# A change to a kernel

A Trainium2 kernel in raw Bass. Each change is traced through the code before it is run; then its result is given, and at the end why.

## The inputs

From the reference program:

~~~python
kernel_name = 'mk_xattn_ffn_d4_seqx_r8_1363f0'
~~~

The reference program's inputs, by name, type and shape:

~~~text
x: float32 [16, 128, 256]
ctx_2048: float32 [16, 128, 256]
mask_1xSxS2_ff0: float32 [1, 128, 128]
mask_BxS2_ff1: float32 [16, 128]
L0_xattn_Wq: float32 [256, 2048]
L0_xattn_bq: float32 [2048]
L0_xattn_Wk: float32 [256, 512]
L0_xattn_bk: float32 [512]
L0_xattn_Wv: float32 [256, 512]
L0_xattn_bv: float32 [512]
L0_xattn_Wo: float32 [2048, 256]
L0_xattn_qn_w: float32 [128]
L0_xattn_kn_w: float32 [128]
L0_ffn_w_gate: float32 [256, 1024]
L0_ffn_w_up: float32 [256, 1024]
L0_ffn_w_down: float32 [1024, 256]
L1_xattn_Wq: float32 [256, 256]
L1_xattn_bq: float32 [256]
L1_xattn_Wk: float32 [256, 256]
L1_xattn_bk: float32 [256]
L1_xattn_Wv: float32 [256, 256]
L1_xattn_bv: float32 [256]
L1_xattn_Wqf: float32 [64, 16]
L1_xattn_Wkf: float32 [64, 16]
L1_xattn_Wo: float32 [256, 256]
L1_xattn_bo: float32 [256]
L1_ffn_wg_router: float32 [32, 256]
L1_ffn_w_gate: float32 [32, 256, 176]
L1_ffn_w_up: float32 [32, 256, 176]
L1_ffn_w_down: float32 [32, 176, 256]
L1_ffn_ws_gate: float32 [256, 352]
L1_ffn_ws_up: float32 [256, 352]
L1_ffn_ws_down: float32 [352, 256]
L2_xattn_wq: float32 [256, 256]
L2_xattn_bq: float32 [256]
L2_xattn_wkv: float32 [512, 256]
L2_xattn_bkv: float32 [512]
L2_xattn_wp: float32 [256, 256]
L2_xattn_bp: float32 [256]
L2_ffn_w_gating: float32 [2, 256, 1024]
L2_ffn_w_linear: float32 [1024, 256]
L3_xattn_Wq: float32 [512, 256]
L3_xattn_Wk: float32 [256, 64]
L3_xattn_Wv: float32 [256, 64]
L3_xattn_Wsk: float32 [256, 64]
L3_xattn_Wsv: float32 [256, 64]
L3_xattn_Wo: float32 [256, 256]
L3_ffn_gate_w: float32 [1024, 256]
L3_ffn_gate_b: float32 [1024]
L3_ffn_val_w: float32 [1024, 256]
L3_ffn_val_b: float32 [1024]
L3_ffn_out_w: float32 [256, 1024]
L3_ffn_out_b: float32 [256]
~~~

## The kernel

This version passes the check below. Parts that the changes do not touch are left out, as marked.

~~~python
import concourse.bass as bass
from concourse import mybir
from contextlib import ExitStack
F32 = mybir.dt.float32
BF16 = mybir.dt.bfloat16
FP8 = mybir.dt.float8e4
I32 = mybir.dt.int32
U32 = mybir.dt.uint32
ALU = mybir.AluOpType
ACT = mybir.ActivationFunctionType
AX = mybir.AxisListType
B, S, H = 16, 128, 256
P = 128
T = B * S
HC = H // P
# ... lines 16 to 34 left out
class Signal:
    def __init__(self, ctx, nc, name, per=1, credit=0):
        self.sem = ctx.enter_context(nc.semaphore(name))
# ... lines 38 to 40 left out
    def at(self, t, k=0):
        value = t * self.per + (self.credit + k + 1)
        assert not isinstance(value, int) or value > 0
        return value
def tile_cols(t, width, count=1):
    return bass.ds(t * width, width * count)
def layernorm(nc, mem, name, keep=False, loads=None):
    ctx = Stage(nc)
    with ctx:
        def sb(what, shape, dt=F32):
            return ctx.enter_context(nc.sbuf_tensor(f"{name}_{what}", shape, dt))
        mean, diff, var, rstd, shift = (sb(w, [P, B]) for w in ("mean", "diff", "var", "rstd", "shift"))
        xn = sb("xn", [P, 4, H])
        turned = [ctx.enter_context(nc.psum_tensor(f"{name}_turned{j}", [P, H], F32)) for j in range(4)]
        step = Signal(ctx, nc, f"{name}_step")
# ... lines 56 to 61 left out
        with nc.Block() as block:
# ... lines 63 to 101 left out
            def _(act):
                act.sem_inc(moved.sem, 4)
                with act.Fori(0, B // 4) as t:
                    for j in range(4):
# ... lines 106 to 112 stand in the diff
    ctx = Stage(nc)
    with ctx:
        def sb(what, shape, dt=F32):
            return ctx.enter_context(nc.sbuf_tensor(f"ga_{what}", shape, dt))
        def bank(what):
            return ctx.enter_context(nc.psum_tensor(f"ga_{what}", [P, 512], F32))
        def signal(what, per=1, credit=0):
            return Signal(ctx, nc, f"ga_{what}", 2 * per, credit)
        w = mem.ga
        xt, ct = sb("xt", [P, 2, HC, P]), sb("ct", [P, 2, HC, P])
# ... lines 123 to 136 left out
        proj = [bank(f"proj{j}") for j in range(2)]
# ... lines 138 to 144 stand in the diff
        unit_slot = {0: 3, 1: 4, 3: 5, 4: 6, 5: 7, 7: 8}
        row_turned, row_moved = Signal(ctx, nc, "ga_row_turned"), Signal(ctx, nc, "ga_row_moved")
        row_stat = Signal(ctx, nc, "ga_row_stat")
        staged = signal("staged", 2)
# ... lines 149 to 173 left out
        stat = signal("stat", 1)
        ready = signal("ready")
        LAST = 2 * NKV - 1
        K_FIRST, Q_FIRST, V_FIRST = 1, 2, 3
        def number(n, last=False):
            b, g = divmod(n, NKV)
            return 6 * b + 3 + g if g < NKV - 1 else 6 * (b + 1) + (0 if last else 2)
        def number_in(t, n, last=False):
# ... lines 182 to 192 left out
        with nc.Block() as block:
# ... lines 194 to 198 left out
            def _(pool):
# ... lines 200 to 221 left out
                def slot(t, n, first, last):
                    b, g = divmod(n, NKV)
                    opening = isinstance(t, int) and t == 0
                    if g == 0 and not last:
                        if opening:
                            pool.wait_ge(row_moved.sem, row_moved.at(unit_of[b + 1]))
                        stage(t, b + 1)
                    if not first:
# ... lines 230 to 235 stand in the diff
                        root_q(t, n + 1)
                    if opening and n == LAST:
                        pool.wait_ge(row_moved.sem, row_moved.at(len(units) - 1))
# ... lines 239 to 241 left out
                pool.wait_ge(row_moved.sem, row_moved.at(0))
# ... lines 243 to 374 left out
            def _(dve):
# ... lines 376 to 449 left out
                def slot(t, n, first, last):
# ... lines 451 to 474 left out
# ... lines 475 to 480 stand in the diff
                dve.wait_ge(mem.bk_loaded.sem, 16)
                bias(0, K_FIRST, k_tok[:, :], w.bk[:, :])
# ... lines 483 to 488 left out
                dve.tensor_tensor(weight[:, :], w.qn[:, :], w.kn[:, :], ALU.mult).then_inc(ready.sem, 1)
# ... lines 490 to 500 left out
            def _(act):
# ... lines 502 to 572 left out
                act.wait_ge(ready.sem, 1)
                move_k(0, 0)
                move_rows(2)
# ... lines 576 to 582 stand in the diff
    ctx = Stage(nc)
    with ctx:
        def sb(what, shape, dt=F32):
            return ctx.enter_context(nc.sbuf_tensor(f"sf_{what}", shape, dt))
        def bank(what):
            return ctx.enter_context(nc.psum_tensor(f"sf_{what}", [P, 512], F32))
        def signal(what, per=1, credit=0):
            return Signal(ctx, nc, f"sf_{what}", per, credit)
        w = mem.sf
        xt = sb("xt", [P, HC, P])
# ... lines 593 to 600 left out
        ht = sb("ht", [P, I // P, P])
# ... lines 602 to 609 stand in the diff
        sized = signal("sized", 2)
# ... lines 611 to 613 left out
        turn = signal("turn", 2, 2)
# ... lines 615 to 617 left out
        stat = signal("stat")
# ... lines 619 to 634 stand in the diff
                        for out, weight in ((gate, w.wg), (up, w.wu)):
                            for c in range(HC):
                                last = pe.matmul(out[n][:, :], xt[:, c, :], weight[:, c, n * N2:(n + 1) * N2], start=(c == 0), stop=(c == HC - 1))
                        last.then_inc(gated.sem, 1)
                def turn_down(t):
                    pe.wait_ge(sparse.sem, sparse.at(t))
                    for n in range(2):
# ... lines 642 to 645 left out
                        last.then_inc(turn.sem, 1)
                    pe.wait_ge(added.sem, added.at(t, -1))
                    for n in range(2):
                        pe.wait_ge(moved.sem, moved.at(t, n))
# ... lines 650 to 659 stand in the diff
                act.sem_inc(silued.sem, 2)
                act.sem_inc(moved.sem, 2)
                def silu(t, n):
                    act.wait_ge(gated.sem, gated.at(t, n))
                    act.wait_ge(multiplied.sem, multiplied.at(t, n - 2))
                    act.activation(act_g[:, n * N2:(n + 1) * N2], gate[n][:, :], ACT.Silu).then_inc(silued.sem, 1)
                def sizes(t, n):
                    act.wait_ge(multiplied.sem, multiplied.at(t, n))
                    if n == 0:
                        act.wait_ge(sparse.sem, sparse.at(t, -1))
                    act.activation(size[:, n * N2:(n + 1) * N2], h[:, n * N2:(n + 1) * N2], ACT.Abs).then_inc(sized.sem, 1)
                def move(t):
                    act.wait_ge(downed.sem, downed.at(t, -1))
# ... lines 673 to 688 stand in the diff
                dve.sem_inc(multiplied.sem, 2)
# ... lines 690 to 694 left out
                def multiply(t):
                    dve.wait_ge(sparse.sem, sparse.at(t, -1))
                    for n in range(2):
                        dve.wait_ge(silued.sem, silued.at(t, n))
                        dve.tensor_tensor(h[:, n * N2:(n + 1) * N2], act_g[:, n * N2:(n + 1) * N2], up[n][:, :], ALU.mult).then_inc(multiplied.sem, 1)
                def sparsify(t):
# ... lines 701 to 715 left out
                    dve.wait_ge(turn.sem, turn.at(t, -1))
# ... lines 717 to 722 left out
                def update(t):
                    dve.wait_ge(downed.sem, downed.at(t))
                    row = mem.x_tile(t)
# ... lines 726 to 737 stand in the diff
CAP_TILES = CAP // P
# ... lines 739 to 748 left out
GROUP = 4
GROUPS = B // GROUP
# ... lines 751 to 760 left out
        self.tensor, self.at = tensor, 0
    def take(self, shape, dt=F32):
# ... lines 763 to 767 left out
    def shaped(self, shape, dt=F32):
# ... lines 769 to 776 left out
class Router:
    def __init__(self, nc, ctx, mem, arena):
        def sb(what, shape, dt=F32):
            return arena.shaped(shape, dt)
        def signal(what):
            return Signal(ctx, nc, f"mr_{what}")
        self.mem = mem
        self.mean, self.diff, self.var, self.rstd, self.shift = (sb(x, [P, B]) for x in ("mean", "diff", "var", "rstd", "shift"))
        self.top_of, self.total = sb("top_of", [P, B]), sb("total", [P, B])
        self.prob, self.slot = sb("prob", [P, B, NE]), sb("slot", [P, B, NE])
        self.top, self.index = sb("top", [P, B, 8]), sb("index", [P, B, 8], U32)
        self.lane, self.row = sb("lane", [P, NE]), sb("row", [P, 1])
        self.chosen, self.product = sb("chosen", [P, TOPK, GROUP, NE], BF16), sb("product", [P, TOPK, GROUP, NE])
        self.picks, self.before = sb("picks", [P, B, NE], BF16), sb("before", [P, B + 1, NE], BF16)
# ... lines 791 to 802 left out
        self.ready = signal("ready")
        self.step = signal("step")
        self.var_ready, self.rooted = signal("var_ready"), signal("rooted")
        self.scaled = signal("scaled")
        self.turned, self.moved = signal("turned"), signal("moved")
# ... lines 808 to 810 left out
        self.done = 0
# ... lines 812 to 831 left out
        mean, diff, var = self.mean[:, cols], self.diff[:, cols], self.var[:, cols]
# ... lines 833 to 838 left out
    def root(self, pool, g):
        a, b = g * GROUP, (g + 1) * GROUP
        pool.wait_ge(self.var_ready.sem, self.var_ready.at(g))
        pool.tensor_tensor(self.rstd[:, a:b], self.var[:, a:b], self.mem.half[:, 0:GROUP], ALU.pow).then_inc(self.rooted.sem, 1)
    def shifts(self, dve, g):
        a, b = g * GROUP, (g + 1) * GROUP
        dve.wait_ge(self.rooted.sem, self.rooted.at(g))
        self.then(dve, dve.scalar_tensor_tensor(self.shift[:, a:b], self.mean[:, a:b], -0.5, self.rstd[:, a:b], ALU.mult, ALU.mult))
# ... lines 847 to 860 left out
    def move(self, act, n):
        act.wait_ge(self.turned.sem, self.turned.at(n))
        act.activation(self.mem.xnt[:, :, n * 2 * P:(n + 1) * 2 * P].rearrange("p c (i s) -> p i c s", i=2),
                       self.pairs[:, :].rearrange("p (i c s) -> p i c s", i=2, c=HC), ACT.Copy).then_inc(self.moved.sem, 1)
# ... lines 865 to 916 left out
    def find_slots(self, dve, g):
# ... lines 918 to 928 left out
        top = self.group(self.top, g)[:, :, 0:TOPK]
# ... lines 930 to 946 left out
    def own(self, dve):
# ... lines 948 to 962 left out
        dve.tensor_scalar(self.both[:, 1, :], self.mem.ident[:, :], self.base[:, 0:1], None, ALU.mult).then_inc(self.owned.sem, 1)
# ... lines 964 to 966 left out
    def make_list(self, dve):
# ... lines 968 to 973 left out
        self.did(dve.tensor_scalar(self.place[:, :], self.owner_i[:, :], RING - 1, None, ALU.bitwise_and))
# ... lines 975 to 981 stand in the diff
    D1 = D + 1
    FC = NH * F // P
    G = GROUPS
    ctx = Stage(nc)
    with ctx:
        def sb(what, shape, dt=F32):
            return ctx.enter_context(nc.sbuf_tensor(f"la_{what}", shape, dt))
        def bank(what):
            return ctx.enter_context(nc.psum_tensor(f"la_{what}", [P, 512], F32))
        def signal(what):
            return Signal(ctx, nc, f"la_{what}")
# ... lines 993 to 1002 left out
        mixed_t = sb("mixed_t", [P, HC, P])
        proj = [bank(f"proj{j}") for j in range(2)]
        feat = proj
        value, pair, mix, turned = bank("value"), bank("pair"), bank("mix"), bank("turned")
        router.pairs, router.scores = bank("route"), bank("scores")
        NP = 2 * HC + FC
        ready, staged = signal("ready"), signal("staged")
        projected, moved = signal("projected"), signal("moved")
        featured, masked = signal("featured"), signal("masked")
        valued, v_moved = signal("valued"), signal("v_moved")
        paired, kv_moved = signal("paired"), signal("kv_moved")
        mixed_s, z_step, normed = signal("mixed"), signal("z_step"), signal("normed")
# ... lines 1015 to 1020 stand in the diff
        with nc.Block() as block:
            @block.sync
            def _(sp):
                sp.dma_start(mem.moe.wr[:, :, :], mem.moe.wr_source).then_inc(route_loaded.sem, 16)
                sp.wait_ge(route_loaded.sem, 16)
            @block.gpsimd
            def _(pool):
                pool.wait_ge(mem.slots_zeroed.sem, 16 * mem.zero_loads)
                pool.memset(v[:, :, :], 1.0).then_inc(ready.sem, 1)
                pool.memset(own[:, :, :, :], 0.0).then_inc(ready.sem, 1)
                pool.wait_ge(ready.sem, 2)
# ... lines 1032 to 1037 stand in the diff
                    if t % TG == 1 and t // TG < G - 2:
                        router.root(pool, t // TG + 1)
                    router.scatter(pool, t)
                router.root(pool, G - 1)
# ... lines 1042 to 1049 stand in the diff
                        behind(pe, masked, 2 * TG * t - 2 + n)
# ... lines 1051 to 1059 stand in the diff
                    if j == 0:
# ... lines 1061 to 1065 left out
                def pair_up(t, j):
                    i = t * TG + j
                    pe.wait_ge(masked.sem, masked.at(2 * i + 1))
                    pe.wait_ge(v_moved.sem, v_moved.at(i))
# ... lines 1070 to 1080 left out
                def turn_mixed(t, j):
# ... lines 1082 to 1086 left out
                    last.then_inc(turn.sem, 1)
                def sum_up(t, j):
                    pe.wait_ge(t_moved.sem, t_moved.at(t * TG + j))
                    for c in range(HC):
                        last = pe.matmul(turned[:, H:2 * H], mixed_t[:, c, :], w.wo[:, c, :], start=(c == 0), stop=(c == HC - 1))
                    last.then_inc(summed.sem, 1)
# ... lines 1093 to 1098 stand in the diff
                        project(t, HC + m, [(w.wk[:, c, m * P:(m + 1) * P], mem.ctxt[:, c, cols]) for c in range(HC)])
                    for f in range(FC):
# ... lines 1101 to 1103 left out
                        if g >= 0 and f == 3:
# ... lines 1105 to 1110 stand in the diff
                        features_values(t, j)
                        if j >= 2:
                            sum_up(t, j - 2)
# ... lines 1114 to 1119 stand in the diff
# ... lines 1120 to 1122 left out
                    turn_mixed(t, TG - 1)
# ... lines 1124 to 1129 stand in the diff
                        act.wait_ge(projected.sem, projected.at(t * NP + n))
                        if n < 2 * HC:
                            out, bias = ((qt, w.bq), (kt, w.bk))[n // HC]
                            ins = act.activation(out[:, n % HC, :], proj[n % 2][:, :], ACT.Identity, bias=bias[:, n % HC:n % HC + 1])
# ... lines 1134 to 1136 left out
                        if g >= 0 and n == 2 * HC + 3:
                            router.move(act, 2 * g)
                        if g >= 0 and n == 2 * HC + 5:
                            router.move(act, 2 * g + 1)
# ... lines 1141 to 1154 stand in the diff
                    dve.wait_ge(valued.sem, valued.at(i))
                    dve.tensor_tensor(v[:, :, 0:D], value[:, 0:H].rearrange("p (h d) -> p h d", h=NH),
                                      w.bv[:, :].rearrange("p (h d) -> p h d", h=NH), ALU.add).then_inc(v_moved.sem, 1)
# ... lines 1158 to 1178 left out
                def update(t, j):
# ... lines 1180 to 1183 left out
                    dve.wait_ge(summed.sem, summed.at(i))
                    dve.tensor_tensor(row, row, turned[:, H:2 * H], ALU.add).then_inc(added.sem, 1)
                    dve.wait_ge(added.sem, added.at(i))
                    dve.bn_stats(mem.stats[:, i, :], row).then_inc(counted.sem, 1)
                for t in range(G):
                    g = t - 1
                    if g >= 0:
                        dve.wait_ge(counted.sem, counted.at(t * TG - 1))
                        router.variance(dve, g)
                        router.shifts(dve, g)
                        router.scale(dve, g)
# ... lines 1195 to 1216 left out
def moe(nc, mem, A, router, norm):
# ... lines 1218 to 1222 left out
    ctx = Stage(nc)
    with ctx:
        def sb(what, shape, dt=F32):
            return ctx.enter_context(nc.sbuf_tensor(f"moe_{what}", shape, dt))
        def bank(what):
            return ctx.enter_context(nc.psum_tensor(f"moe_{what}", [P, 512], F32))
        def shared(what, per=1, credit=0):
            return Signal(ctx, nc, f"md_{what}", per, credit)
        def signal(what, per=1, credit=0):
            return Signal(ctx, nc, f"me_{what}", per, credit)
# ... lines 1233 to 1259 left out
        xt = sb("xt", [P, 2, HC, P])
        act_e, h_e = sb("act_e", [P, 2, FE]), sb("h_e", [P, 2, EC * P])
        ht_e = sb("ht_e", [P, 2, EC, P])
        gate, up = ([bank(f"{x}{j}") for j in range(2)] for x in ("gate", "up"))
        turned, down, pairs, scores = bank("turned"), bank("down"), bank("pairs"), bank("scores")
        both, turned_x, turned_h, down_e = gate, up, turned, [down, pairs]
        second = places[:, 0:B * H].rearrange("p (t n) -> p t n", t=B)
        router.pairs, router.scores = pairs, scores
# ... lines 1268 to 1270 left out
        ready = shared("ready")
        gated = shared("gated")
        silued = shared("silued")
# ... lines 1274 to 1297 left out
        valued, v_moved = signal("valued"), signal("v_moved")
        read = [signal(f"read{g}") for g in range(GROUPS)]
        stat = signal("stat")
# ... lines 1301 to 1312 left out
        with nc.Block() as block:
# ... lines 1314 to 1511 left out
                def silu(u):
                    rows = P if u % KC < KC - 1 else REST
                    act.wait_ge(gated.sem, gated.at(u))
                    if u >= 2:
                        act.wait_ge(multiplied.sem, multiplied.at(u - 2))
                    act.activation(act_g[0:rows, u % 2, :], gate[u % 2][0:rows, :], ACT.Silu).then_inc(silued.sem, 1)
# ... lines 1518 to 1567 left out
            def _(dve):
                def multiply(u):
                    rows = P if u % KC < KC - 1 else REST
                    dve.wait_ge(silued.sem, silued.at(u))
                    if u >= KC + 1:
                        dve.wait_ge(downed.sem, downed.at((u - KC - 1) // KC * GROUP + GROUP - 1))
                    dve.tensor_tensor(ht[0:rows, u % (KC + 1), :], act_g[0:rows, u % 2, :], up[u % 2][0:rows, :], ALU.mult).then_inc(multiplied.sem, 1)
# ... lines 1575 to 1639 left out
                for t in range(B):
# ... lines 1641 to 1648 left out
                    dve.bn_stats(mem.stats[:, t, :], row).then_inc(stat.sem, 1)
                    if t % GROUP == GROUP - 1:
                        g = t // GROUP
                        dve.wait_ge(stat.sem, stat.at(t))
# ... lines 1653 to 1660 left out
ROUND = 1.5 * 2.0 ** 23
# ... lines 1662 to 1675 stand in the diff
        dve.wait_ge(self.step.sem, self.done)
    def variance(self, dve, a, b):
        stats = self.mem.stats[:, a:b, :]
        m, d, v = self.mean[:, a:b], self.diff[:, a:b], self.var[:, a:b]
# ... lines 1680 to 1685 left out
    def root(self, pool, n, a, b):
        pool.wait_ge(self.var_ready.sem, self.var_ready.at(n))
        pool.tensor_tensor(self.rstd[:, a:b], self.var[:, a:b], self.mem.half[:, 0:b - a], ALU.pow).then_inc(self.rooted.sem, 1)
    def shifts(self, dve, n, a, b):
        dve.wait_ge(self.rooted.sem, self.rooted.at(n))
        dve.scalar_tensor_tensor(self.shift[:, a:b], self.mean[:, a:b], -0.5, self.rstd[:, a:b], ALU.mult, ALU.mult).then_inc(self.shifted.sem, 1)
    def norm(self, act, t, n):
        act.wait_ge(self.shifted.sem, self.shifted.at(n))
        act.activation(self.rows(t // GROUP)[:, t % GROUP, :], self.mem.x[:, t, :], ACT.Identity,
                       bias=self.shift[:, t:t + 1], scale=self.rstd[:, t:t + 1]).then_inc(self.normed.sem, 1)
    def scales(self, dve, g):
        a, b = g * GROUP, (g + 1) * GROUP
        step = self.mem.x_step[:, a:b]
# ... lines 1699 to 1713 left out
        act.activation(row, row, ACT.Identity, bias=bias, scale=self.scale[:, t:t + 1]).then_inc(self.lifted.sem, 1)
# ... lines 1715 to 1723 left out
class QuantizedWeights:
    def __init__(self, nc, ctx, mem, name, pairs, loaded, arena, turned):
        def sb(what, shape, dt=F32):
            return ctx.enter_context(nc.sbuf_tensor(f"{name}_{what}", shape, dt))
        self.pairs, self.ident, self.loaded, self.turned = pairs, mem.ident, loaded, turned
        self.top, self.step_of, self.per = (sb(w, [P, len(pairs), HC]) for w in ("top", "step_of", "per"))
        self.shifted, self.rounded = (arena.take([P, len(pairs) * HC * H]).rearrange("p (i c n) -> p i c n", i=len(pairs), c=HC) for _ in range(2))
        self.step = Signal(ctx, nc, f"{name}_step")
        self.turn = Signal(ctx, nc, f"{name}_turn")
        self.moved = Signal(ctx, nc, f"{name}_moved")
    def vector(self, dve, i):
        step, top, step_of, per = self.step, self.top, self.step_of, self.per
# ... lines 1736 to 1738 left out
        source, _ = self.pairs[i]
# ... lines 1740 to 1760 left out
        _, target = self.pairs[i]
# ... lines 1762 to 1768 left out
    G = GROUPS
    LASTB = B - 1
    ctx = Stage(nc)
    with ctx:
        def sb(what, shape, dt=F32):
            return ctx.enter_context(nc.sbuf_tensor(f"qa_{what}", shape, dt))
        def bank(what):
            return ctx.enter_context(nc.psum_tensor(f"qa_{what}", [P, 512], F32))
        def signal(what):
            return Signal(ctx, nc, f"qa_{what}")
# ... lines 1779 to 1784 left out
        top, bias = sb("top", [P, U, UH]), sb("bias", [P, U, UH])
# ... lines 1786 to 1788 left out
        shifted, rounded = sb("shifted", [P, H]), sb("rounded", [P, H])
        ot = sb("ot", [P, HC, P])
        score = [bank(f"score{k}") for k in range(U)]
        turned = [bank(f"turned{j}") for j in range(2)]
        mix, od = bank("mix"), bank("od")
        query = [mix, od]
        ready = signal("ready")
# ... lines 1796 to 1799 left out
        turn, pt_moved, mixed_s, mt_moved, backed = signal("turn"), signal("pt_moved"), signal("mixed"), signal("mt_moved"), signal("backed")
        chain, turn_o, o_moved, downed = signal("chain"), signal("turn_o"), signal("o_moved"), signal("downed")
        biased, added = signal("biased"), signal("added")
        def behind(engine, sig, n):
            if n >= 0:
                engine.wait_ge(sig.sem, sig.at(n))
# ... lines 1806 to 1953 left out
                def move_mixed(t):
                    act.wait_ge(turn_o.sem, turn_o.at(t))
                    behind(act, downed, t - 1)
                    act.activation(ot[:, :, :].rearrange("p c n -> p (c n)"), od[:, 0:H], ACT.Copy).then_inc(o_moved.sem, 1)
# ... lines 1958 to 2058 left out
        self.small, self.half = (arena.take([P, 2 * self.WIDTH], FP8).rearrange("p (j n) -> p j n", j=2) for _ in range(2))
        self.over = arena.take([P, 2 * self.WIDTH], BF16).rearrange("p (j n) -> p j n", j=2)
        self.halved = Signal(ctx, nc, f"{name}_halved")
        self.step = Signal(ctx, nc, f"{name}_step", per=4)
# ... lines 2063 to 2066 left out
        source, _ = self.pieces[i]
# ... lines 2068 to 2071 left out
        step = self.step
        if i == 0:
            dve.wait_ge(self.loaded.sem, 16 * self.loads)
        source, target = self.pieces[i]
        small, half, over = self.small[:, i % 2, :], self.half[:, i % 2, :], self.over[:, i % 2, :]
# ... lines 2077 to 2090 left out
    TG = 4
    GT = TG * P
    G = B // TG
# ... lines 2094 to 2096 left out
    ctx = Stage(nc)
    with ctx:
        def sb(what, shape, dt=BF16):
            return ctx.enter_context(nc.sbuf_tensor(f"gf_{what}", shape, dt))
        def bank(what, banks=1):
            return ctx.enter_context(nc.psum_tensor(f"gf_{what}", [P, banks, 512], F32))
        def signal(what, per=1):
            return Signal(ctx, nc, f"gf_{what}", per)
# ... lines 2105 to 2109 left out
        square, cube, part, inner, root, tanh, more, gate, lin, prod, under = (
            sb(x, [P, 2, UC, GT]) for x in ("square", "cube", "part", "inner", "root", "tanh", "more", "gate", "lin", "prod", "under"))
        half = sb("half", [P, 2, UC, GT], FP8)
        small, over = sb("small", [P, 2, FC, GT], FP8), sb("over", [P, 2, FC, GT])
# ... lines 2114 to 2132 left out
        stat = signal("stat", TG)
# ... lines 2134 to 2314 left out
    TG = 4
    GT = TG * P
    NP = 4
    ctx = Stage(nc)
    with ctx:
        def sb(what, shape, dt=F32):
            return ctx.enter_context(nc.sbuf_tensor(f"wp_{what}", shape, dt))
        def bank(what):
            return ctx.enter_context(nc.psum_tensor(f"wp_{what}", [P, 512], F32))
        def signal(what, per=1, credit=0):
            return Signal(ctx, nc, f"wp_{what}", per, credit)
# ... lines 2326 to 2329 left out
        value = [bank(f"value{j}") for j in range(2)]
        zeros = sb("zeros", [W_CTX, WV])
        padded = signal("padded")
        staged = signal("staged", 2 * TG)
# ... lines 2334 to 2336 left out
        v_moved = signal("v_moved", TG, 2)
# ... lines 2338 to 2431 left out
    ctx = Stage(nc)
    with ctx:
        def sb(what, shape, dt=F32):
            return ctx.enter_context(nc.sbuf_tensor(f"wa_{what}", shape, dt))
        def bank(what):
            return ctx.enter_context(nc.psum_tensor(f"wa_{what}", [P, 512], F32))
        def signal(what, per=1, credit=0):
            return Signal(ctx, nc, f"wa_{what}", 2 * per, credit)
# ... lines 2440 to 2446 left out
        top = sb("top", [P, LOWS, QUAD])
# ... lines 2448 to 2453 left out
        turned = [bank(f"turned{j}") for j in range(2)]
# ... lines 2455 to 2464 left out
        turn = signal("turn", U, 2)
# ... lines 2466 to 2476 left out
        stat = signal("stat", 1)
# ... lines 2478 to 2620 left out
                def move_mixed(t, j, u):
                    act.wait_ge(mixed_s.sem, mixed_s.at(t, j * (U // 2) + 2 * u + 1))
                    act.wait_ge(backed.sem, backed.at(t, 2 * j + u - 2))
                    act.activation(mt[:, u, :], mix_t[:, :], ACT.Copy).then_inc(mt_moved.sem, 1)
# ... lines 2625 to 2755 left out
        def sb(what, shape, dt=F32):
            return ctx.enter_context(nc.sbuf_tensor(f"{name}_{what}", shape, dt))
# ... lines 2758 to 2760 left out
        self.up, self.down = sb("up", [P, M]), sb("down", [P, M])
# ... lines 2762 to 2764 left out
        self.step = Signal(ctx, nc, f"{name}_step")
        self.summed = Signal(ctx, nc, f"{name}_summed")
# ... lines 2767 to 2774 left out
        for i, (source, _, _) in enumerate(self.matrices):
            dve.tensor_reduce(self.sums[:, i:i + 1], source, AX.X, ALU.add, apply_absolute_value=True).then_inc(self.step.sem, 1)
    def means(self, dve):
        step, M = self.step, len(self.matrices)
        dve.wait_ge(self.summed.sem, 1)
        for i, (source, _, mean) in enumerate(self.matrices):
            dve.tensor_scalar(mean, self.total[:, i:i + 1], 1.0 / (P * source.shape[1]), 1e-5, ALU.mult, ALU.max).then_inc(step.sem, 1)
        dve.wait_ge(step.sem, 2 * M)
        for i, (_, _, mean) in enumerate(self.matrices):
# ... lines 2784 to 2787 left out
        step, M = self.step, len(self.matrices)
        source, target, _ = self.matrices[i]
# ... lines 2790 to 2797 left out
    ctx = Stage(nc)
    with ctx:
        def sb(what, shape, dt=F32):
            return ctx.enter_context(nc.sbuf_tensor(f"tf_{what}", shape, dt))
        def bank(what, dt=F32):
            return ctx.enter_context(nc.psum_tensor(f"tf_{what}", [P, 2048 // (2 if dt == BF16 else 4)], dt))
        def signal(what):
            return Signal(ctx, nc, f"tf_{what}")
        w = mem.tf
        scale_g, scale_v = sb("scale_g", [P, B]), sb("scale_v", [P, B])
        pre, gate, val, prod, shifted = (sb(x, [P, F]) for x in ("pre", "gate", "val", "prod", "shifted"))
# ... lines 2809 to 2814 left out
        turned, down, turned_in = bank("turned", BF16), bank("down"), bank("turned_in", BF16)
# ... lines 2816 to 2824 left out
        gated, valued = signal("gated"), signal("valued")
        pre_made, val_made, silued, multiplied = signal("pre"), signal("val"), signal("silued"), signal("multiplied")
        chain, per_made = signal("chain"), signal("per")
        lifted, rounded_s = signal("lifted"), signal("rounded")
        turn, moved, downed, added = signal("turn"), signal("moved"), signal("downed"), signal("added")
        def behind(engine, sig, n):
            if n >= 0:
                engine.wait_ge(sig.sem, sig.at(n))
# ... lines 2833 to 2883 left out
                def silu(n):
                    behind(act, multiplied, n - 1)
                    for h in range(2):
                        act.wait_ge(pre_made.sem, pre_made.at(2 * n + h))
                        act.activation(gate[:, h * HALF:(h + 1) * HALF], pre[:, h * HALF:(h + 1) * HALF], ACT.Silu).then_inc(silued.sem, 1)
# ... lines 2889 to 2894 left out
                def move(n):
                    act.wait_ge(turn.sem, turn.at(n))
                    behind(act, downed, n - 1)
                    act.activation(ht[:, :, :].rearrange("p c s -> p (c s)"), turned[:, :], ACT.Copy).then_inc(moved.sem, 1)
# ... lines 2899 to 2991 left out
    def x_tile(self, t):
        return self.tile(self.x, t)
# ... lines 2994 to 2996 left out
    def sb(name, shape, dt=F32):
        return scope.enter_context(nc.sbuf_tensor(name, shape, dt))
# ... lines 2999 to 3010 left out
    def sb(name, shape, dt=F32):
        return arena.shaped(shape, dt)
# ... lines 3013 to 3023 left out
        def sb(name, shape, dt=F32):
            return ctx.enter_context(nc.sbuf_tensor(f"wa_{name}", shape, dt))
# ... lines 3026 to 3034 left out
        def sb(name, shape, dt=F32):
            return ctx.enter_context(nc.sbuf_tensor(f"tf_{name}", shape, dt))
# ... lines 3037 to 3040 left out
def load_first(sp, mem, A):
# ... lines 3042 to 3067 left out
def fill_constants(pool, mem, zeros_set):
# ... lines 3069 to 3079 left out
def load_behind(sp, mem, A, zeros_set):
# ... lines 3081 to 3105 left out
def program(nc, A, out):
    ctx = ExitStack()
    mem = Memory()
    with ctx:
        def sb(name, shape, dt=F32, scope=ctx):
            return scope.enter_context(nc.sbuf_tensor(name, shape, dt))
# ... lines 3112 to 3120 left out
        mem.values = mem.early[:, 0:VALUES]
        mem.xn = mem.values[:, 0:B * XW].rearrange("p (t n) -> p t n", t=B)
# ... lines 3123 to 3128 stand in the diff
        mem.bk_loaded = Signal(ctx, nc, "bk_loaded")
# ... lines 3130 to 3137 left out
        mem.mixed = nc.dram_tensor("mixed", (T, H), F32, kind="Internal").ap()
# ... lines 3139 to 3141 left out
        zeros_set = Signal(ctx, nc, "zeros_set")
# ... lines 3143 to 3159 left out
        g.wg, g.wu = sb("sf_wg", [P, HC, 1024], F32, w0), sb("sf_wu", [P, HC, 1024], F32, w0)
# ... lines 3161 to 3177 stand in the diff
        fourth_rows = mem.early[:, VALUES:VALUES + B * H].rearrange("p (g t n) -> p g t n", g=GROUPS, t=GROUP)
        hold = lambda name, shape: sb(name, shape, F32, w1)
        fourth = RowsNorm(nc, route, "ln4", mem, hold, lambda g: fourth_rows[:, g, :, :], lambda g: fourth_rows[:, g, :, :], values=True)
# ... lines 3181 to 3213 left out
def host_layout(inputs):
# ... lines 3215 to 3243 left out
    gate, up = (a.pop(f"L1_ffn_w_{x}").reshape(NE, HC, P, FE) for x in ("gate", "up"))
    down = a.pop("L1_ffn_w_down")
# ... lines 3246 to 3263 left out
~~~

## The check

Each version is built for the chip and then run in the instruction-level simulator with its race detector on. The run must end, and the outputs must be finite and agree with the reference within bounds. A version can fail by a data race, a semaphore race, a deadlock, NaN or inf, wrong values, a read of memory that it has not written, or a refusal by the build. The simulator fills memory that was never written with NaN and refuses most reads of bytes that still belong to an earlier tile.

## Change 1, to the kernel above

~~~diff
--- before.py
+++ after.py
@@ -106,7 +106,7 @@
                         act.wait_ge(turn_done.sem, turn_done.at(t, j))
                         act.activation(mem.xnt[:, :, bass.ds((t * 4 + j) * P, P)],
                                        turned[j][:, :].rearrange("p (c s) -> p c s", c=HC), ACT.Copy).then_inc(moved.sem, 1)
-def gqa_attention(nc, mem, load_first, load_behind, fill):
+def gqa_attention(nc, mem, load_first, load_behind, fill, norm_next):
     NH, NKV, D = 16, 4, 128
     G = NH // NKV
     EPS = 1e-6
@@ -138,7 +138,7 @@
         turned, turned_p, mixed, summed = bank("turned"), bank("turned_p"), bank("mixed"), bank("summed")
         scored = [bank(f"scored{j}") for j in range(2)]
         xn, warm = sb("xn", [P, GROUP, H]), sb("warm", [P, 1])
-        first_norm = RowsNorm(nc, ctx, "ln0", mem, sb, lambda g: xn, None, values=False)
+        first_norm = RowsNorm(nc, ctx, "ln0", mem, sb, lambda g: xn, None, values=None)
         units = [(0,), (1,)] + [(t, t + 1) for t in range(2, B, 2)]
         unit_of = {t: u for u, tiles in enumerate(units) for t in tiles}
         unit_out = [turned_p[:, 0:H], turned_p[:, H:2 * H], mixed[:, :]] + [turned[:, :]] * 6
@@ -230,6 +230,8 @@
                         norm(t, n - 1)
                     if opening and n in (2, 4):
                         root_rows(1 + n // 2)
+                    if isinstance(t, int) and t == B // 2 - 1 and n in (1, 3, 5):
+                        norm_next.root(pool, n // 2, n // 2 * GROUP, (n // 2 + 1) * GROUP)
                     if g == 2 and not last:
                         root_k(t, b + 1)
                     if not (last and g == NKV - 1):
@@ -475,6 +477,12 @@
                     if early and n in (1, 3):
                         sums(2 + n // 2)
                         spread(2 + n // 2)
+                    if isinstance(t, int) and t == B // 2 - 1:
+                        if n in (0, 2, 4):
+                            dve.wait_ge(stat.sem, stat.at(t, -3))
+                            norm_next.variance(dve, n // 2 * GROUP, (n // 2 + 1) * GROUP)
+                        if n in (2, 4, 6):
+                            norm_next.shifts(dve, n // 2 - 1, (n // 2 - 1) * GROUP, n // 2 * GROUP)
                 sums(0)
                 spread(0)
                 shift_rows(0)
@@ -576,7 +584,7 @@
                 norm_rows(3)
                 passes(act, slot)
                 move_out(B // 2 - 1, LAST)
-def sparse_ffn(nc, mem):
+def sparse_ffn(nc, mem, norm, norm_next):
     I = 1024
     N2 = I // 2
     Q = I // 4
@@ -602,8 +610,10 @@
         gate = [bank(f"gate{j}") for j in range(2)]
         up = [bank(f"up{j}") for j in range(2)]
         turned = [bank(f"turned{j}") for j in range(2)]
-        down = bank("down")
-        staged = signal("staged")
+        down, row_t = bank("down"), bank("row_t")
+        xn, ahead = sb("xn", [P, H]), sb("ahead", [P, GROUP, H])
+        row_normed, row_turned, row_moved = signal("row_normed"), signal("row_turned"), signal("row_moved")
+        ahead_normed, ahead_turned, ahead_moved = signal("ahead_normed"), signal("ahead_turned"), signal("ahead_moved")
         gated = signal("gated", 2, 1)
         silued = signal("silued", 2, 2)
         multiplied = signal("multiplied", 2, 2)
@@ -619,16 +629,26 @@
         with nc.Block() as block:
             @block.gpsimd
             def _(pool):
-                with pool.Fori(0, B) as t:
-                    pool.wait_ge(gated.sem, gated.at(t, -1))
-                    pool.tensor_copy(xt[:, :, :], mem.xnt[:, :, bass.ds(t * P, P)]).then_inc(staged.sem, 1)
+                norm.root(pool, GROUPS - 1, B - GROUP, B)
+                norm_next.root(pool, 0, 0, B - GROUP)
             @block.tensor
             def _(pe):
                 for s, n in ((gated, 1), (turn, 2), (downed, 1)):
                     pe.sem_inc(s.sem, n)
                 pe.wait_ge(mem.sf_loaded.sem, 16 * mem.sf_loads)
+                def turn_row(t):
+                    pe.wait_ge(row_normed.sem, row_normed.at(t))
+                    for c in range(HC):
+                        last = pe.transpose(row_t[:, c * P:(c + 1) * P], xn[:, c * P:(c + 1) * P], mem.ident[:, :])
+                    last.then_inc(row_turned.sem, 1)
+                def turn_ahead(k, out):
+                    pe.wait_ge(ahead_normed.sem, ahead_normed.at(2 * k + 1))
+                    for c in range(HC):
+                        for i in range(2):
+                            last = pe.transpose(out[:, (2 * c + i) * P:(2 * c + i + 1) * P], ahead[:, 2 * k + i, c * P:(c + 1) * P], mem.ident[:, :])
+                    last.then_inc(ahead_turned.sem, 1)
                 def gate_up(t):
-                    pe.wait_ge(staged.sem, staged.at(t))
+                    pe.wait_ge(row_moved.sem, row_moved.at(t))
                     for n in range(2):
                         pe.wait_ge(silued.sem, silued.at(t, n - 2))
                         pe.wait_ge(multiplied.sem, multiplied.at(t, n - 2))
@@ -650,10 +670,18 @@
                         for c in range(4 * n, 4 * n + 4):
                             last = pe.matmul(down[:, 0:H], ht[:, c, :], w.wd[:, c, :], start=(c == 0), stop=(c == I // P - 1))
                     last.then_inc(downed.sem, 1)
+                turn_row(0)
                 gate_up(0)
-                with pe.Fori(1, B) as t:
+                turn_row(1)
+                with pe.Fori(1, B - 1) as t:
                     gate_up(t)
+                    turn_row(t + 1)
                     turn_down(t - 1)
+                gate_up(B - 1)
+                turn_down(B - 2)
+                turn_ahead(0, row_t)
+                pe.wait_ge(silued.sem, silued.at(B - 1, 0))
+                turn_ahead(1, gate[0])
                 turn_down(B - 1)
             @block.scalar
             def _(act):
@@ -673,16 +701,49 @@
                     for n in range(2):
                         act.wait_ge(turn.sem, turn.at(t, n))
                         act.activation(ht[:, 4 * n:4 * n + 4, :].rearrange("p c s -> p (c s)"), turned[n][:, :], ACT.Copy).then_inc(moved.sem, 1)
+                def norm_row(t):
+                    if not isinstance(t, int) or t >= 1:
+                        act.wait_ge(row_turned.sem, row_turned.at(t - 1))
+                    act.activation(xn[:, :], mem.x_tile(t), ACT.Identity, bias=norm.shift[:, bass.ds(t, 1)],
+                                   scale=norm.rstd[:, bass.ds(t, 1)]).then_inc(row_normed.sem, 1)
+                def move_row(t):
+                    act.wait_ge(row_turned.sem, row_turned.at(t))
+                    act.activation(xt[:, :, :].rearrange("p c s -> p (c s)"), row_t[:, 0:H], ACT.Copy).then_inc(row_moved.sem, 1)
+                def norm_ahead(t):
+                    act.wait_ge(norm_next.shifted.sem, norm_next.shifted.at(0))
+                    act.activation(ahead[:, t, :], mem.x[:, t, :], ACT.Identity, bias=norm_next.shift[:, t:t + 1],
+                                   scale=norm_next.rstd[:, t:t + 1]).then_inc(ahead_normed.sem, 1)
+                def move_ahead(k, source):
+                    act.wait_ge(ahead_turned.sem, ahead_turned.at(k))
+                    act.activation(mem.xnt[:, :, 2 * k * P:2 * (k + 1) * P], source[:, :].rearrange("p (c s) -> p c s", c=HC),
+                                   ACT.Copy).then_inc(ahead_moved.sem, 1)
+                act.wait_ge(norm.shifted.sem, norm.shifted.at(GROUPS - 2))
+                norm_row(0)
+                move_row(0)
+                norm_row(1)
                 silu(0, 0)
                 sizes(0, 0)
                 silu(0, 1)
                 sizes(0, 1)
-                with act.Fori(1, B) as t:
+                move_row(1)
+                act.wait_ge(norm.shifted.sem, norm.shifted.at(GROUPS - 1))
+                with act.Fori(1, B - 1) as t:
+                    norm_row(t + 1)
                     silu(t, 0)
                     sizes(t, 0)
                     silu(t, 1)
                     move(t - 1)
                     sizes(t, 1)
+                    move_row(t + 1)
+                silu(B - 1, 0)
+                sizes(B - 1, 0)
+                silu(B - 1, 1)
+                move(B - 2)
+                sizes(B - 1, 1)
+                for t in range(GROUP):
+                    norm_ahead(t)
+                move_ahead(0, row_t)
+                move_ahead(1, gate[0])
                 move(B - 1)
             @block.vector
             def _(dve):
@@ -726,12 +787,20 @@
                     dve.tensor_tensor(row, row, down[:, 0:H], ALU.add).then_inc(added.sem, 1)
                     dve.wait_ge(added.sem, added.at(t))
                     dve.bn_stats(mem.stats_tile(t), row).then_inc(stat.sem, 1)
+                norm.variance(dve, B - GROUP, B)
+                norm.shifts(dve, GROUPS - 1, B - GROUP, B)
                 multiply(0)
                 sparsify(0)
-                with dve.Fori(1, B) as t:
+                with dve.Fori(1, B - 1) as t:
                     multiply(t)
                     sparsify(t)
                     update(t - 1)
+                dve.wait_ge(stat.sem, stat.at(B - 3))
+                norm_next.variance(dve, 0, B - GROUP)
+                multiply(B - 1)
+                norm_next.shifts(dve, 0, 0, B - GROUP)
+                sparsify(B - 1)
+                update(B - 2)
                 update(B - 1)
 NE, TOPK, FE, FS = 32, 6, 176, 352
 CAP = 2 * (T * TOPK // NE)
@@ -975,7 +1044,7 @@
         self.then(dve, dve.scalar_tensor_tensor(self.word[:, :], row, 2.0, self.fresh[:, :], ALU.mult, ALU.add))
         self.then(dve, dve.scalar_tensor_tensor(self.word[:, :], self.scores[0:1, 2 * P:3 * P], 2.0 * NE, self.word[:, :], ALU.mult, ALU.add))
         dve.tensor_copy(self.fetch[:, :], self.word[:, :]).then_inc(self.listed.sem, 1)
-def linear_attention(nc, mem, router):
+def linear_attention(nc, mem, router, norm):
     NH, D, F = 16, 16, 64
     TG = GROUP
     GT = TG * P
@@ -1015,6 +1084,8 @@
         turn, t_moved, summed = signal("turn"), signal("t_moved"), signal("summed")
         biased, added, counted = signal("biased"), signal("added"), signal("counted")
         route_loaded = signal("route_loaded")
+        xn = sb("xn", [P, 2, H])
+        row_normed, row_turned, row_moved = signal("row_normed"), signal("row_turned"), signal("row_moved")
         def behind(engine, sig, n):
             if n >= 0:
                 engine.wait_ge(sig.sem, sig.at(n))
@@ -1032,6 +1103,7 @@
                 for r in range(2):
                     pool.memset(own[r * F:(r + 1) * F, :, r, :], 1.0).then_inc(ready.sem, 1)
                 pool.wait_ge(ready.sem, 4)
+                norm.root(pool, 1, B - GROUP, B)
                 router.constants(pool)
                 router.root(pool, 0)
                 for t in range(EARLY_ROWS):
@@ -1042,8 +1114,6 @@
             @block.tensor
             def _(pe):
                 pe.wait_ge(mem.la_loaded.sem, 16 * mem.la_loads)
-                pe.wait_ge(ready.sem, 4)
-                pe.wait_ge(route_loaded.sem, 16)
                 def project(t, n, pairs):
                     behind(pe, moved, t * NP + n - 2)
                     if n < 2:
@@ -1051,9 +1121,16 @@
                     for c, (lhs, rhs) in enumerate(pairs):
                         last = pe.matmul(proj[n % 2][:, :], lhs, rhs, start=(c == 0), stop=(c == len(pairs) - 1))
                     last.then_inc(projected.sem, 1)
+                def turn_row(i):
+                    pe.wait_ge(row_normed.sem, row_normed.at(i))
+                    pe.wait_ge(v_moved.sem, v_moved.at(i))
+                    for c in range(HC):
+                        last = pe.transpose(value[:, H + c * P:H + (c + 1) * P], xn[:, i % 2, c * P:(c + 1) * P], mem.ident[:, :])
+                    last.then_inc(row_turned.sem, 1)
                 def features_values(t, j):
                     i = t * TG + j
                     behind(pe, v_moved, i - 1)
+                    behind(pe, row_moved, min(i, B - GROUP) - 1)
                     for c in range(HC):
                         last = pe.matmul(value[:, 0:H], mem.ctxt[:, c, i * P:(i + 1) * P], w.wv[:, c, :], start=(c == 0), stop=(c == HC - 1))
                     last.then_inc(valued.sem, 1)
@@ -1093,6 +1170,8 @@
                 for t in range(G):
                     g = t - 1
                     cols = slice(t * GT, (t + 1) * GT)
+                    if t >= 1:
+                        pe.wait_ge(row_moved.sem, row_moved.at(t * TG - 1))
                     for m in range(HC):
                         project(t, m, [(w.wq[:, c, m * P:(m + 1) * P], mem.xnt[:, c, cols]) for c in range(HC)])
                     for m in range(HC):
@@ -1105,6 +1184,8 @@
                             router.turn(pe, 2 * g)
                         if g >= 0 and f == 5:
                             router.turn(pe, 2 * g + 1)
+                    if g == 0:
+                        pe.wait_ge(route_loaded.sem, 16)
                     if g >= 0:
                         router.logits(pe, g)
                     for j in range(TG):
@@ -1114,6 +1195,8 @@
                         if j >= 1:
                             mix_up(t, j - 1)
                         pair_up(t, j)
+                        if t < G - 1:
+                            turn_row(t * TG + j)
                         if j >= 1:
                             turn_mixed(t, j - 1)
                         if g >= 0 and j == 2:
@@ -1124,6 +1207,21 @@
                     sum_up(t, TG - 1)
             @block.scalar
             def _(act):
+                def norm_row(i):
+                    t = i + GROUP
+                    act.wait_ge(norm.shifted.sem, norm.shifted.at(t // (B - GROUP)))
+                    behind(act, row_turned, i - 2)
+                    act.activation(xn[:, i % 2, :], mem.x[:, t, :], ACT.Identity, bias=norm.shift[:, t:t + 1],
+                                   scale=norm.rstd[:, t:t + 1]).then_inc(row_normed.sem, 1)
+                def move_row(i):
+                    t = i + GROUP
+                    act.wait_ge(row_turned.sem, row_turned.at(i))
+                    act.activation(mem.xnt[:, :, t * P:(t + 1) * P], value[:, H:2 * H].rearrange("p (c s) -> p c s", c=HC),
+                                   ACT.Copy).then_inc(row_moved.sem, 1)
+                def move_mixed(i):
+                    act.wait_ge(turn.sem, turn.at(i))
+                    behind(act, summed, i - 1)
+                    act.activation(mixed_t[:, :, :].rearrange("p c s -> p (c s)"), turned[:, 0:H], ACT.Copy).then_inc(t_moved.sem, 1)
                 for t in range(G):
                     g = t - 1
                     for n in range(NP):
@@ -1141,14 +1239,21 @@
                     if g >= 0:
                         router.exp(act, g)
                     for j in range(TG):
-                        i = t * TG + j
-                        act.wait_ge(turn.sem, turn.at(i))
-                        behind(act, summed, i - 1)
-                        act.activation(mixed_t[:, :, :].rearrange("p c s -> p (c s)"), turned[:, 0:H], ACT.Copy).then_inc(t_moved.sem, 1)
+                        if t < G - 1:
+                            if j == 0:
+                                norm_row(t * TG)
+                            move_row(t * TG + j)
+                            if j < TG - 1:
+                                norm_row(t * TG + j + 1)
+                        if j >= 1:
+                            move_mixed(t * TG + j - 1)
+                    move_mixed(t * TG + TG - 1)
             @block.vector
             def _(dve):
+                norm.variance(dve, B - GROUP, B)
                 dve.wait_ge(mem.la_loaded.sem, 16 * mem.la_loads)
                 dve.wait_ge(ready.sem, 4)
+                norm.shifts(dve, 1, B - GROUP, B)
                 def features_values(t, j):
                     i = t * TG + j
                     behind(dve, paired, i - 1)
@@ -1662,14 +1767,16 @@
 class RowsNorm:
     def __init__(self, nc, ctx, name, mem, sb, rows, out, values):
         self.mem, self.rows, self.out, self.values = mem, rows, out, values
-        self.mean, self.diff, self.var, self.rstd, self.shift, self.top, self.scale = (
-            sb(f"{name}_{x}", [P, B]) for x in ("mean", "diff", "var", "rstd", "shift", "top", "scale"))
-        self.step = Signal(ctx, nc, f"{name}_step")
+        self.mean, self.diff, self.var, self.rstd, self.shift = (
+            sb(f"{name}_{x}", [P, B]) for x in ("mean", "diff", "var", "rstd", "shift"))
+        self.step, self.done = Signal(ctx, nc, f"{name}_step"), 0
         self.var_ready, self.rooted = Signal(ctx, nc, f"{name}_var_ready"), Signal(ctx, nc, f"{name}_rooted")
         self.shifted, self.normed = Signal(ctx, nc, f"{name}_shifted"), Signal(ctx, nc, f"{name}_normed")
+        if values is None:
+            return
+        self.top, self.scale = sb(f"{name}_top", [P, B]), sb(f"{name}_scale", [P, B])
         self.scaled, self.lifted = Signal(ctx, nc, f"{name}_scaled"), Signal(ctx, nc, f"{name}_lifted")
         self.rounded = Signal(ctx, nc, f"{name}_rounded")
-        self.done = 0
     def then(self, dve, ins):
         ins.then_inc(self.step.sem, 1)
         self.done += 1
@@ -3123,6 +3230,9 @@
         mem.ternary_biases = [A[f"L3_ffn_{x}_b"] for x in ("gate", "val", "out")]
         mem.tf_loaded = Signal(ctx, nc, "tf_loaded")
         mem.ternary_sources = [A[f"L3_ffn_{x}_w"] for x in ("gate", "val", "out")]
+        small = [{x: sb(f"ln_{x}{k}", [P, B]) for x in ("mean", "diff", "var", "rstd", "shift")} for k in range(2)]
+        norms = {n: RowsNorm(nc, ctx, f"ln{n}", mem, lambda what, shape: small[n % 2][what.split("_")[1]], None, None, values=None)
+                 for n in (1, 2)}
         mem.x_loaded = [Signal(ctx, nc, f"x_loaded{g}") for g in range(GROUPS)]
         mem.ident_set, mem.half_set = Signal(ctx, nc, "ident_set"), Signal(ctx, nc, "half_set")
         mem.ctx_loaded = Signal(ctx, nc, "ctx_loaded")
@@ -3161,17 +3271,15 @@
         g.wd = sb("sf_wd", [P, 8, H], F32, w0)
         mem.sf_loaded = Signal(ctx, nc, "sf_loaded")
         gqa_attention(nc, mem, lambda sp: load_first(sp, mem, A), lambda sp: load_behind(sp, mem, A, zeros_set),
-                      lambda pool: fill_constants(pool, mem, zeros_set))
-        layernorm(nc, mem, "ln1")
-        sparse_ffn(nc, mem)
-        layernorm(nc, mem, "ln2")
+                      lambda pool: fill_constants(pool, mem, zeros_set), norms[1])
+        sparse_ffn(nc, mem, norms[1], norms[2])
         route = Stage(nc)
         route.__enter__()
         free = Arena(mem.early[:, VALUES:])
         mem.moe = Memory()
         mem.moe.wr, mem.moe.wr_source = free.shaped([P, HC, NE]), A["L1_ffn_wg_router"].rearrange("(c p) n -> p c n", p=P)
         router = Router(nc, route, mem, free)
-        linear_attention(nc, mem, router)
+        linear_attention(nc, mem, router, norms[2])
         w0.close()
         w1 = ExitStack()
         hold_weights(nc, mem, w1)
~~~

### Trace

**Step 1. The hunks, in order.**
- `gqa_attention` gains `norm_next`. `first_norm` takes `values=None`.
- gqa pool slot: at t=7, n=1,3,5, `norm_next.root` for groups 0,1,2.
- gqa dve slot: at t=7, variance at n=0,2,4 and shifts at n=2,4,6.
- `sparse_ffn`: `staged` goes. PSUM bank `row_t`, SBUF `xn` and `ahead`, and six row/ahead semaphores arrive. Pool, PE, ACT and DVE streams change, and the last trip is peeled.
- `linear_attention`: `xn` [P,2,H], three row semaphores, the upper half of bank `value`, two PE waits removed or moved, and `move_mixed` delayed by one tile.
- `RowsNorm`: returns early on `values is None`. `done` moves up.
- program: two norms over `small[n % 2]`. Both `layernorm` calls are removed.

**Step 2. Do the norm objects build?** For n=1, `"ln1_mean".split("_")[1]` gives "mean" and tensors come from `small[1]`; n=2 takes `small[0]`. The lambda is called inside the constructor, so its `n` is current. The two norms share no bytes. Tensor `ln_mean0` does not collide with `ga_ln0_mean`. The early return skips only top, scale, scaled, lifted and rounded; root, shifts and variance use `done`, `step`, `var_ready`, `rooted` and `shifted`, all set before it. `root(pool, 0, 0, 12)` reads `mem.half[:, 0:12]`; the width of `half` is in left-out lines.

**Step 3. gqa counts.** `stat = signal("stat", 1)` has per=2, so `stat.at(7, -3)` = 14-3+1 = 12, meaning tiles 0..11. The three variances cover 0..3, 4..7 and 8..11. DVE at n=0 gives var_ready 1; Pool at n=1 waits for 1 and gives rooted 1; DVE at n=2 does variance 1, then shifts 0 waiting for rooted 1. The same holds for n=3/4 and n=5/6, ending at shifted=3. Could the engines block each other? Pool's wait at n=1 concerns DVE's earlier slot 0, and DVE's at n=2 concerns Pool's slot 1, so the added edges go backwards in slot number. The bodies of `passes` and of the DVE slot are left out; an integer t=7 is suggested by `move_out(B // 2 - 1, LAST)`.

**Step 4. sparse_ffn banks and start.** Banks are gate 2, up 2, turned 2, down and `row_t`: 8, which is all of PSUM. ACT waits shifted>=3 (already there) and normalises tile 0. PE `turn_row(0)` waits row_normed 1. ACT `move_row(0)` waits row_turned 1, fills `xt`, and gives row_moved 1. ACT `norm_row(1)` waits row_turned.at(0)=1, so `xn` has been read. PE `gate_up(0)` waits row_moved 1, then `turn_row(1)` overwrites `row_t`, whose reader finished before row_moved 1. ACT `move_row(1)` waits row_turned 2; that transpose follows the matmuls of `gate_up(0)`, and the Trainium skill (TensorE) says matmuls complete in program order, so `xt` is free.

**Step 5. Middle trip, t=7.** ACT: `norm_row(8)` waits row_turned 8 (tile 7 turned in PE's trip 6), then silu(7,0), sizes, silu(7,1), move(6), sizes, `move_row(8)` waiting row_turned 9. PE: `gate_up(7)` waits row_moved 8 (end of ACT trip 6), `turn_row(8)` waits row_normed 9, then `turn_down(6)`. No circle arises. Group 3 needs shifted 4: DVE runs `norm.variance(12,16)` first, Pool roots on var_ready.at(3)=4, and DVE shifts on rooted 4. ACT waits for 4 before its loop. Does `norm_row(t)` race with the x update of tile t? The update follows downed(t), which follows gate_up(t), row_moved and so the read. Ordered.

**Step 6. The last trip.** DVE's loop ends at t=14 with update(13), so stat is 14, and `stat.at(13)`=14 is met. Variance over 0..11 is safe. After multiply(15) come the shifts; Pool's root waits only on var_ready 1. ACT after sizes(15,1) runs four `norm_ahead`, waiting shifted 1. PE after `turn_down(14)` waits ahead_normed 2, then writes `row_t`, whose last reader gave row_moved 16, awaited by `gate_up(15)`. Then silued.at(15,0)=33, which is two credits plus 31: silu(15,0) has read `gate[0]`. Both `move_ahead` calls precede `move(15)`, and both `turn_ahead` calls precede `turn_down(15)`. `turn_down(14)` needs move(14), which precedes the ahead work on ACT. It completes.

**Step 7. Is the ahead layout right?** Slots are (2c+i)*128, maximum 4*128=512 columns, one full bank. The rearrange with c=HC gives s=256 as i then row, matching `xnt[:, c, 2k*P + i*P + s]`. The x tiles 0..3 were updated before stat 14. fp32 into fp32 transposes with a fp32 identity are legal.

**Step 8. linear_attention start.** DVE variance(12,16), then ready 4, then shifts on rooted.at(1)=2; Pool's root waits var_ready 2 after its own ready 4. DVE's later bn_stats on tiles 12..15 come after that variance has finished. PE lost `ready` >= 4: it guarded `v`. `pair_up` waits v_moved(i), and DVE writes `v` only after its ready wait, so the memset is ordered by transitivity. `own` has no printed PE reader. The wait on `route_loaded` is placed before the first `router.logits`, at g=0.

**Step 9. The shared bank `value`.** PE writes the upper half, DVE reads the lower, ACT reads the upper. The Trainium skill (PSUM) says any two engines in one bank and quadrant collide, even at disjoint columns. PE `turn_row(i)` waits v_moved(i), so DVE is out. `features_values(i)` waits row_moved(min(i,12)-1): i=1 gives 1, i=7 gives 7, i=12..15 gives 12. So ACT is out before PE rewrites, and DVE reads only after `valued(i)`. The first-matmul clear harms nothing, since no sum is open between groups.

**Step 10. Counts and circles there.** `norm_row(i)` covers tiles 4..15; t//12 selects shifted 1 or 2. `xn` slot i%2 waits row_turned(i-2). Group t waits row_moved = 4t: 4, 8, 12. By hand: PE j=2 does features (row_moved 2), sum_up(0) (t_moved from ACT's j=1), `turn_row(2)`, turn_mixed(1). ACT j=2 does move_row(2), norm_row(3), move_mixed(1), which needs summed(0), issued earlier. At the end move_mixed(3) needs summed(2); its call is in left-out lines 1120-1122 or nearby. `router.move` writes xnt of group t-1, `move_row` group t+1, and projections read group t: disjoint.

**Step 11. Space.** Growth is 5 KiB in sf, 2 KiB in la and 640 bytes of norms. The total cannot be formed.

**Step 12. Weighing.** No printed line leaves an access unordered or a wait unmet. The remaining doubts are the width of `half`, SBUF room and the unseen slot bodies. The riskiest new access is `turn_row` into bank `value` beside DVE's and ACT's reads, closed by `pe.wait_ge(v_moved.sem, v_moved.at(i))` and `behind(pe, row_moved, min(i, B - GROUP) - 1)`. The forecast is a pass.

Verdict before the run: it passes the check (chance of passing: 84 in 100).

### Result

The version passed the check. It also gave the right result on a Trainium2 chip.

## Why change 1 passed

A near version deadlocked:

~~~text
DeadlockException: Deadlock detected!
simulate(): machine quiescent with 40 timeline(s) still parked — deadlock:
  core 0 I-3439: parked on SemWait { wait: SyncWait { sync_type: semaphore, id: 107, ant_name: Some("ln2_var_ready"), wait_mode: sem_ge_imm, wait_value: Some(2), wait_reg: None }, receive_overhead_ns: 35 }
  core 0 I-3650: parked on SemWait { wait: SyncWait { sync_type: semaphore, id: 216, ant_name: Some("la_ready"), wait_mode: sem_ge_imm, wait_value: Some(4), wait_reg: None }, receive_overhead_ns: 12 }
[cut]
~~~

From that version to this one:

~~~diff
--- before.py
+++ after.py
@@ -1097,5 +1097,4 @@
             @block.gpsimd
             def _(pool):
-                norm.root(pool, 1, B - GROUP, B)
                 pool.wait_ge(mem.slots_zeroed.sem, 16 * mem.zero_loads)
                 pool.memset(v[:, :, :], 1.0).then_inc(ready.sem, 1)
@@ -1105,4 +1104,5 @@
                     pool.memset(own[r * F:(r + 1) * F, :, r, :], 1.0).then_inc(ready.sem, 1)
                 pool.wait_ge(ready.sem, 4)
+                norm.root(pool, 1, B - GROUP, B)
                 router.constants(pool)
                 router.root(pool, 0)
@@ -1115,6 +1115,4 @@
             def _(pe):
                 pe.wait_ge(mem.la_loaded.sem, 16 * mem.la_loads)
-                pe.wait_ge(ready.sem, 4)
-                pe.wait_ge(route_loaded.sem, 16)
                 def project(t, n, pairs):
                     behind(pe, moved, t * NP + n - 2)
@@ -1187,4 +1185,6 @@
                         if g >= 0 and f == 5:
                             router.turn(pe, 2 * g + 1)
+                    if g == 0:
+                        pe.wait_ge(route_loaded.sem, 16)
                     if g >= 0:
                         router.logits(pe, g)
@@ -1251,6 +1251,8 @@
             @block.vector
             def _(dve):
+                norm.variance(dve, B - GROUP, B)
                 dve.wait_ge(mem.la_loaded.sem, 16 * mem.la_loads)
                 dve.wait_ge(ready.sem, 4)
+                norm.shifts(dve, 1, B - GROUP, B)
                 def features_values(t, j):
                     i = t * TG + j
@@ -1289,6 +1291,4 @@
                     dve.wait_ge(added.sem, added.at(i))
                     dve.bn_stats(mem.stats[:, i, :], row).then_inc(counted.sem, 1)
-                norm.variance(dve, B - GROUP, B)
-                norm.shifts(dve, 1, B - GROUP, B)
                 for t in range(G):
                     g = t - 1
~~~

The fragile place is the start of `linear_attention`, where Pool and DVE depend on each other twice. `norm.root(pool, 1, ...)` waits for `ln2_var_ready` 2, which only DVE's `norm.variance(dve, B - GROUP, B)` raises. DVE's `dve.wait_ge(ready.sem, 4)` needs Pool's memsets.

In the near version Pool began with `norm.root`, ahead of every `ready` increment, while DVE waited for `ready` 4 ahead of its variance. Neither could move. The message shows both ends: one wait on `ln2_var_ready` for 2 and one on `la_ready` for 4. It does not name engines. The first is Pool by the code; I-3650 is likely DVE or PE, since both held that wait.

Here DVE runs `norm.variance` before any wait of its block on `ready`, and Pool runs `norm.root` only after its own `pool.wait_ge(ready.sem, 4)`. Pool's memsets therefore finish without DVE, `var_ready` reaches 2 without Pool, and `norm.shifts` follows on rooted 2. Either move alone would break this circle by the code; neither was run alone.

The deciding rule comes from the code: each engine takes its stream in order, so a wait placed before an increment withholds it. The overview page agrees that engines have their own instruction streams and meet only through semaphores.

The trace in hindsight. The forecast was right. Step 8 decided it: it puts DVE's variance before ready 4 and Pool's root after its own ready 4, with var_ready 2 and rooted 2, though it never says outright that the opposite order would deadlock. Steps 4, 5, 6, 9 and 10 recount correctly, including stat 14, silued 33 and row_moved 4, 8, 12. Step 3 rested on left-out slot and `passes` bodies, and step 10 on the unseen `sum_up` call. The pass settles the doubts on the width of `half`, SBUF room and those bodies for the build and simulator; the right result on a chip was reported separately.

To carry over. When a normalisation split over Pool and DVE moves into a block with its own setup handshake, list each engine's first waits and increments in order and check that no engine waits for a value whose producer stands behind a wait on that engine's later increments.
